# A change to a kernel

A Trainium2 kernel in raw Bass. Each change is traced through the code before it is run; then its result is given, and at the end why.

## The inputs

From the reference program:

~~~python
kernel_name = 'mk_decoder_preln_d1_seqx_r2_241b6b'
~~~

The reference program's inputs, by name, type and shape:

~~~text
x: float32 [8, 224, 512]
ctx_1024: float32 [8, 750, 512]
L0_attn_mask: int32 [2, 1024]
L0_attn_q_w: float32 [512, 512]
L0_attn_q_b: float32 [512]
L0_attn_k_w: float32 [512, 512]
L0_attn_k_b: float32 [512]
L0_attn_v_w: float32 [512, 512]
L0_attn_v_b: float32 [512]
L0_attn_out_w: float32 [512, 512]
L0_attn_out_b: float32 [512]
L0_xattn_Wq: float32 [512, 512]
L0_xattn_bq: float32 [512]
L0_xattn_Wkv: float32 [512, 1024]
L0_xattn_bkv: float32 [1024]
L0_xattn_Wo: float32 [512, 512]
L0_xattn_bo: float32 [512]
L0_ffn_Wr: float32 [8, 512]
L0_ffn_br: float32 [8]
L0_ffn_Wl1: float32 [8, 512, 2048]
L0_ffn_bl1: float32 [8, 2048]
L0_ffn_Wl2: float32 [8, 1024, 512]
L0_ffn_bl2: float32 [8, 512]
L0_ffn_biases_N: float32 [8]
~~~

## The kernel

This version passes the check below. Parts that the changes do not touch are left out, as marked.

~~~python
from contextlib import ExitStack
import numpy as np
import concourse.bass as bass
from concourse import mybir
F32 = mybir.dt.float32
F32R = mybir.dt.float32r
I32 = mybir.dt.int32
U32 = mybir.dt.uint32
ALU = mybir.AluOpType
ACT = mybir.ActivationFunctionType
AX = mybir.AxisListType
P = 128
BANK = 512
B, S, D = 8, 224, 512
CTX = 750
KT = D // P
HEADS, DH = 16, 32
GROUPS = HEADS // 4
QR = S // 2
CR = CTX // 6
TOK = B * S
# ... lines 22 to 24 left out
STEPS = B * GROUPS
DMA = 16
# ... lines 27 to 30 left out
    whole = rows // DMA * DMA
# ... lines 32 to 40 left out
class Core:
    def __init__(self, nc, sems, clears=False):
        self.nc = nc
        self.stack = ExitStack()
        self.lasting = sems
        self.sems = sems.semaphores
# ... lines 47 to 56 left out
    def sb(self, name, shape, dt=F32):
        return self.stack.enter_context(self.nc.sbuf_tensor(name, shape, dt))
    def bank(self, name):
        return self.stack.enter_context(self.nc.psum_tensor(name, [P, BANK], F32))
    def sem(self, name):
        self.sems.append(self.nc.alloc_semaphore(name=name))
        return self.sems[-1]
EXPERTS, HID = 8, 1024
TILES = TOK // QR
STEP_ROWS = P
MOST_STEPS = -(-TOK // STEP_ROWS)
FIRST_TILES = 12
FIRST_STEPS = 3
FIRST_ROWS = FIRST_STEPS * STEP_ROWS
SPOTS = EXPERTS * MOST_STEPS + 1
# ... lines 72 to 75 left out
HCH = 4
HC = HID // HCH
def opening_phase(nc, sems, *, x, ctx, weights, biases, q, k, v, middle, w_raw, xh, k_lin_out, k_hot_out, q_rows_out, first_qk, first_ctx, first_max, ident):
    TT = 4
    N = TT * QR
    CHUNKS = TOK // N
    TB, OB = 3, 5
    RING, VR = 3, 2
    ROWS = 4 * HEADS
    rows_p = "(t p) d -> p t d"
    m_hi, m_lo, c_in, m_b_col = middle
    names = ["wq", "wk", "wv"]
    raw_at = {"wq": 0, "wk": 1, "wv": 0, "wo": 1, "m_wk": 0, "m_wv": 1, "m_wq": 0}
    turn_at, prod_at = {}, {}
    def note(table, *key):
        table[key] = len(table)
# ... lines 92 to 98 left out
    for kk in range(KT):
        note(turn_at, "h", 0, kk)
    note(turn_at, "wq", 1)
    for ch in range(CHUNKS):
# ... lines 103 to 112 left out
    with Core(nc, sems) as c:
        grid_and_q = c.sb("z_grid", [ROWS + 4, CTX])
        lin_and_hot = c.sb("z_k_lin", [ROWS + 4, CTX])
        grid, q_rows = grid_and_q[0:ROWS, :], grid_and_q[ROWS:ROWS + 4, 0:S]
        k_lin, k_hot = lin_and_hot[0:ROWS, :], lin_and_hot[ROWS:ROWS + 4, :]
# ... lines 118 to 122 left out
        w_hi = {n: c.sb(f"p_{n}_hi", [P, KT, D], F32R) for n in names}
# ... lines 124 to 141 left out
        o_bank = [c.bank(f"p_o_bank{i}") for i in range(OB)]
        w_loaded = {n: c.sem(f"p_{n}_loaded") for n in raw_at}
# ... lines 144 to 157 left out
        t_ready = c.sem("p_t_ready")
# ... lines 159 to 162 left out
        o_free = c.sem("p_o_free")
# ... lines 164 to 171 left out
        turn = c.sem("p_turn")
# ... lines 173 to 175 left out
        with nc.Block() as block:
            @block.sync
            def _(sp):
# ... lines 179 to 189 left out
                        sp.dma_start((q if n == "wq" else k)[m, part, :, N * ch:N * ch + N], as_f32(tile[:, i, :])).then_inc(t_stored[i], DMA)
                def store_v(ch, t):
                    sp.wait_ge(o_free, prod_at["wv", ch, t] + 1)
                    sp.sem_inc(turn, 1)
                    r0 = N * ch + QR * t
                    sp.dma_start(v[r0:r0 + QR, :], v_sb[:, t % VR, :]).then_inc(v_stored[t % VR], DMA)
                def load_first():
                    for n in ("m_wv", "m_wq"):
                        sp.wait_ge(w_ready[n], KT)
                    sp.sem_inc(turn, 1)
                    for r, (q_part, k_part) in enumerate(zip(QUERY_PARTS, KEY_PARTS)):
                        rows = slice(DH * r, DH * r + DH)
                        for tile, dram, part in ((first_qk[0], q, q_part), (first_qk[1], k, k_part)):
                            sp.dma_start(as_f32(tile[rows, :, :]), dram[0, part, :, 0:S].rearrange("(h p) t -> p h t", p=DH)).then_inc(first_loaded, DMA)
                for i in range(2):
                    t0 = TT // 2 * i
                    sp.dma_start(xh[:, 0, t0:t0 + TT // 2, :], x[QR * t0:QR * t0 + N // 2, :].rearrange(rows_p, p=QR)).then_inc(x_first_loaded[i], DMA)
                sp.dma_start(w_raw[:, raw_at["wq"], 0, :], weights["wq"][0:P, :]).then_inc(w_first_loaded, DMA)
                sp.dma_start(w_raw[:, raw_at["wq"], 1:KT, :], weights["wq"][P:D, :].rearrange("(k p) n -> p k n", p=P)).then_inc(w_loaded["wq"], DMA)
                load_w("wk")
                for j, n in enumerate(("wq", "wk", "m_wk", "m_wq")):
                    sp.dma_start(b_raw[:, j, :], biases[n].rearrange("(m p) -> p m", p=P),
                                 allow_slow_non_contiguous=True).then_inc(bias_loaded, DMA)
                sp.dma_start(v_bias[:, :], biases["wv"].partition_broadcast(P)).then_inc(bias_loaded, DMA)
                load_w_behind("wv", "wq")
                for ch in range(CHUNKS):
                    for m in range(KT):
                        store_t("wq", ch, m)
                    if ch == 0:
                        load_w_behind("wo", "wk")
                    if ch == 1:
# ... lines 221 to 236 stand in the diff
                for i in range(VR):
                    sp.wait_ge(v_stored[i], CHUNKS * TT // VR * DMA)
            @block.gpsimd
            def _(pool):
                done = [0]
                def then(instruction):
                    done[0] += 1
                    instruction.then_inc(grid_step, 1)
                    pool.wait_ge(grid_step, done[0])
                def load_x(ch):
                    if ch >= 2:
                        pool.wait_ge(t_ready, turn_at["h", ch - 2, KT - 1] + 1)
                        pool.sem_inc(turn, 1)
                    pool.dma_start(xh[:, ch % 2, :, :], x[N * ch:N * ch + N, :].rearrange(rows_p, p=QR)).then_inc(x_loaded[ch % 2], DMA)
                pool.wait_ge(w_loaded["wk"], DMA)
                pool.sem_inc(turn, 1)
# ... lines 253 to 286 left out
            def _(pe):
# ... lines 288 to 351 left out
                def first_scores(hh):
# ... lines 353 to 355 left out
                    rows = slice(0, 3 * DH)
# ... lines 357 to 360 left out
                for ch in range(CHUNKS):
                    for n in ("wq", "wk"):
# ... lines 363 to 366 left out
                    for t in range(TT):
                        project("wv", ch, t)
                        if ch + 1 < CHUNKS:
                            turn_h(ch + 1, t)
                        else:
# ... lines 372 to 377 stand in the diff
                    n = turn_at[key]
                    act.wait_ge(t_ready, n + 1)
                    act.activation(hi, t_bank[n % TB][:, 0:width], ACT.Copy, scale=scale).then_inc(thi_ready, 1)
                def weight_hi(n, part):
                    at = turn_at[n, part]
                    out = w_hi[n][:, :, P * part:P * part + P] if n in BY_ROWS else w_hi[n][:, part:part + 1, :]
                    act.wait_ge(t_ready, at + 1)
                    act.activation(out, t_bank[at % TB][:, :].rearrange("p (k n) -> p k n", k=KT if n in BY_ROWS else 1),
                                   ACT.Copy, scale=QSCALE if n == "wq" else 1.0).then_inc(thi_ready, 1)
                def hidden_hi(ch, kk):
                    turned(("h", ch, kk), hT_hi[:, ch % 2, kk, :], N)
                def middle_hi(n, kk):
                    act.wait_ge(w_loaded[n], DMA)
                    act.activation(w_hi[n][:, kk, :], w_raw[:, raw_at[n], kk, :], ACT.Copy, scale=QSCALE if n == "m_wq" else 1.0).then_inc(whi_ready[n], 1)
# ... lines 392 to 428 left out
            def _(dve):
# ... lines 430 to 540 left out
def constants(nc, sems, ident):
    cleared = sems.enter_context(nc.semaphore("const_cleared"))
    with nc.Block() as block:
        @block.gpsimd
        def _(pool):
            pool.memset(ident[:, :], 0.0).then_inc(cleared, 1)
            pool.wait_ge(cleared, 1)
            pool.affine_select(out=ident[:, :], in_=ident[:, :], compare_op=ALU.not_equal, fill=1.0,
                               base=0, pattern=[[-1, P]], channel_multiplier=1)
def step_parts(first):
    rows = 3 * DH + 4
    return (first[0:rows, 0:4 * S].rearrange("p (h t) -> p h t", h=4),
            first[0:rows, 4 * S:8 * S].rearrange("p (h t) -> p h t", h=4))
def chunk_parts(second):
    n = KT * 4 * CR
    return (second[:, 0:n].rearrange("p (k n) -> p k n", k=KT), second[:, n:2 * n].rearrange("p (k n) -> p k n", k=KT))
def first_parts(first):
# ... lines 558 to 564 stand in the diff
    CU = KT + CT
    UNITS = CHUNKS * CU
    LATE = 5
# ... lines 568 to 570 left out
    SLOTS = 3
# ... lines 572 to 574 left out
    KB = KA + 4
    LIN = CTX - 2 * CR
    rows2 = "(t p) d -> p t d"
    v_parts = len(row_parts(CR))
    w_hi, w_lo, c_in, b_col = middle
# ... lines 580 to 590 left out
    turn_at, prod_at = {}, {}
    def note(table, *key):
        table[key] = len(table)
    for s in range(STEPS):
        for hh in range(4):
# ... lines 596 to 618 left out
    for kk in range(KT):
# ... lines 620 to 625 left out
    with Core(nc, sems, clears=True) as c:
# ... lines 627 to 636 left out
        k_st = c.sb("m_k_st", [KB, SLOTS, 4, S], F32R)
# ... lines 638 to 659 left out
        or_bank = c.bank("m_or_bank")
        t_bank = [c.bank(f"m_t_bank{i}") for i in range(2)]
        o_bank = [c.bank(f"m_o_bank{i}") for i in range(2)]
        cross_bank = [s_bank, *st_bank]
        cross_parts = [first_parts(first), first_parts(second)]
        cross_ready = c.sem("m_cross_ready")
        cross_done = c.sem("m_cross_done")
# ... lines 667 to 675 left out
        t_ready = c.sem("m_t_ready")
# ... lines 677 to 680 left out
        o_free = c.sem("m_o_free")
# ... lines 682 to 697 left out
        k_stored = [c.sem(f"m_k_stored{i}") for i in range(RING)]
        cv_stored = [c.sem(f"m_cv_stored{i}") for i in range(VR)]
# ... lines 700 to 705 stand in the diff
            def _(sp):
                def load_qk(s):
                    b, g, i = s // GROUPS, s % GROUPS, (s - 1) % SLOTS
                    if s > SLOTS:
                        sp.wait_ge(st_ready, 4 * (s - SLOTS + 1))
                        sp.sem_inc(turn, 1)
                    for r, (q_part, k_part) in enumerate(zip(QUERY_PARTS, KEY_PARTS)):
                        rows = slice(DH * r, DH * r + DH)
                        for tile, dram, part in ((q_at[s], q1, q_part), (k_at[s], k1, k_part)):
                            sp.dma_start(as_f32(tile[rows, :, :]), dram[g, part, :, S * b:S * b + S]
                                         .rearrange("(h p) t -> p h t", p=DH)).then_inc(qk_loaded[i], DMA)
                def load_v(s):
                    b, g, i = s // GROUPS, s % GROUPS, s % SLOTS
                    if s >= SLOTS:
                        sp.wait_ge(pv_done, s - SLOTS + 1)
                        sp.sem_inc(turn, 1)
                    sp.dma_start(v_sb[:, i, :, :], v1[S * b:S * b + S, P * g:P * g + P]
                                 .rearrange(rows2, p=QR)).then_inc(v_loaded[i], DMA)
                def store_unit(n):
                    ch, m = unit_of(n)
                    sp.wait_ge(o_free, prod_at["ctx", ch, m] + 1)
# ... lines 727 to 736 left out
                def store_x1(b):
                    sp.wait_ge(o_free, prod_at["out", b, 1] + 1)
                    sp.sem_inc(turn, 1)
                    sp.dma_start(x1[S * b:S * b + S, :].rearrange(rows2, p=QR), x_new[:, :, :]).then_inc(x1_stored, DMA)
                def store_q(b):
                    for m in range(KT):
                        sp.wait_ge(o_free, prod_at["q", b, m] + 1)
                        sp.sem_inc(turn, 1)
                        for part, tile in enumerate((qt_hi, qt_lo)):
                            sp.dma_start(q2[m, part, :, S * b:S * b + S], as_f32(tile[:, m, :])).then_inc(q_stored[m], DMA)
                def load_cross(g, tile):
                    tile_q, tile_k = first_parts(tile)
                    for r, (q_part, k_part) in enumerate(zip(QUERY_PARTS, KEY_PARTS)):
                        rows = slice(DH * r, DH * r + DH)
                        for part_of, dram, part, n in ((tile_q, q2, q_part, S), (tile_k, k2, k_part, CTX)):
                            sp.dma_start(as_f32(part_of[rows, :, :]), dram[g, part, :, 0:n].rearrange("(h p) t -> p h t", p=DH)).then_inc(first_loaded[g], DMA)
                    sp.dma_start(as_f32(tile_k[KA:KA + 4, :, :]), k_lin[g].rearrange("h r c -> r h c")).then_inc(first_loaded[g], DMA)
                    sp.dma_start(as_f32(tile_k[KA + 4:KA + 8, :, :]), k_hot).then_inc(first_loaded[g], DMA)
                    sp.dma_start(as_f32(tile_q[KA:KA + 4, :, :]), q_rows).then_inc(first_loaded[g], DMA)
                load_qk(1)
                load_v(0)
# ... lines 758 to 766 stand in the diff
                    for n in range(unit_begin[s] + 1, unit_begin[s + 1]):
                        store_unit(n)
                    if s == STEPS - 4:
# ... lines 770 to 773 left out
                        sp.sem_inc(turn, 1)
                        load_cross(0, first)
                    if s == STEPS - 2:
                        sp.wait_ge(o_ready, prod_at["ctx", CHUNKS - 2, CU - 1] + 1)
                        sp.sem_inc(turn, 1)
                        load_cross(1, second)
# ... lines 780 to 785 left out
                store_x1(B - 1)
                for n in late_units[2:5]:
# ... lines 788 to 793 stand in the diff
                    sp.wait_ge(cv_stored[i], CHUNKS * CT // VR * v_parts * DMA)
                for m in range(KT):
# ... lines 796 to 798 left out
            def _(pool):
                def load_ctx(ch):
                    if ch > 1:
                        pool.wait_ge(t_ready, turn_at["ctx", ch - 1, KT - 1] + 1)
                        pool.sem_inc(turn, 1)
                    whole = ctx[CN * ch:CN * ch + CN, :].rearrange(rows2, p=CR)
                    for a, z in row_parts(CR):
                        pool.dma_start(c_in[a:z, :, :], whole[a:z, :, :]).then_inc(ctx_loaded, DMA)
                def load_x(b):
                    if b:
                        pool.wait_ge(t_ready, turn_at["h", b - 1, KT - 1] + 1)
                        pool.sem_inc(turn, 1)
# ... lines 811 to 823 left out
                def sums(s, hh):
                    pool.wait_ge(exp_done, 4 * s + hh + 1)
                    if s:
                        pool.wait_ge(pv_done, s)
                    pool.tensor_tensor(prob_sum[:, hh, :], prob[:, hh, 0, :], prob[:, hh, 1, :], ALU.add).then_inc(sum_done, 1)
# ... lines 829 to 860 left out
            def _(pe):
# ... lines 862 to 1030 left out
                turn_h(B - 1, (2, 3))
                cross_scores(11)
                cross_scores(12)
# ... lines 1034 to 1039 stand in the diff
                    n = turn_at[key]
                    act.wait_ge(t_ready, n + 1)
                    act.activation(hi, t_bank[n % 2][:, 0:width], ACT.Copy).then_inc(thi_ready, 1)
                def minus_max(s):
                    n = turn_at["max", s]
                    act.wait_ge(t_ready, n + 1)
                    act.activation(q_at[s][KA:KB, :, :], t_bank[n % 2][0:4, 0:S].unsqueeze(1).broadcast_to([4, 4, S]),
                                   ACT.Copy, scale=-1.0).then_inc(nm_ready, 1)
# ... lines 1048 to 1051 left out
                def keys_hi(n):
                    ch, m = unit_of(n)
                    if m < KT:
# ... lines 1055 to 1058 left out
                        act.activation(kt_hi[:, kk % RING, :], o_bank[u % 2][:, 0:CN], ACT.Identity, bias=b_col[:, 0, m:m + 1]).then_inc(ohi_ready, 1)
                    elif ch + 1 < CHUNKS:
                        turned(("ctx", ch + 1, m - KT), cT_hi[(ch + 1) % 2][:, m - KT, :], CN)
                def queries_hi(b):
                    for m in range(KT):
# ... lines 1064 to 1067 left out
                        act.activation(qt_hi[:, m, :], o_bank[u % 2][:, 0:S], ACT.Identity, bias=b_col[:, 1, m:m + 1]).then_inc(ohi_ready, 1)
# ... lines 1069 to 1079 left out
                act.wait_ge(const_ready, 3)
                last_rows(0)
                for s in range(STEPS):
# ... lines 1083 to 1091 stand in the diff
                        if hh == 3:
                            if s >= 4 and s % 4 == 2:
                                queries_hi(s // 4 - 1)
# ... lines 1095 to 1101 left out
            def _(dve):
# ... lines 1103 to 1210 left out
                cross_maximum(11)
                cross_maximum(12)
# ... lines 1213 to 1219 stand in the diff
    KQ = 3 * DH
    KD = KQ + 4
    KB = KD + 4
    SLOTS = GROUPS
# ... lines 1224 to 1226 left out
    z, pick, mask, before = routing
    rows, x_row, table, table_sb = places["rows"], places["x_row"], places["table"], places["table_sb"]
    w1_raw, w2_raw, w1_hi, w1_lo = (experts[n] for n in ("w1_raw", "w2_raw", "w1_hi", "w1_lo"))
    w2_hi, xT_hi, xT_lo = experts["w2_hi"], experts["xT_hi"], experts["xT_lo"]
    GOES = {20: (0, 8), 28: (8, FIRST_TILES)}
    RANKED = {20: 3, 28: 2}
    MOST = 8
    STORING = 25
# ... lines 1235 to 1238 left out
        table[key] = len(table)
    for hh in range(4):
# ... lines 1241 to 1243 left out
        for hh in range(4):
# ... lines 1245 to 1267 left out
    with Core(nc, sems) as c:
        LOADED = 2
        (q0, k0), (q1, k1), (q2, k2) = first_parts(first), first_parts(second), first_parts(third)
        q_st = [q0, q1, q2, c.sb("a_q_st3", [KB, 4, S], F32R)]
        k_st = [k0, k1, k2, c.sb("a_k_st3", [KB, 4, CTX], F32R)]
# ... lines 1273 to 1282 left out
        row_max = c.sb("a_row_max", [QR, 2, 8])
# ... lines 1284 to 1286 left out
        w_raw = rows
# ... lines 1288 to 1329 left out
        w_hi = c.sb("a_w_hi", [P, KT, D], F32R)
# ... lines 1331 to 1333 left out
        or_bank = [c.bank(f"a_or_bank{i}") for i in range(2)]
# ... lines 1335 to 1338 left out
        const_ready = c.sem("a_const_ready")
        d_ready = c.sem("a_d_ready")
# ... lines 1341 to 1347 stand in the diff
        x_loaded = c.sem("a_x_loaded")
        xb_ready = c.sem("a_xb_ready")
# ... lines 1350 to 1371 left out
        turn = c.sem("a_turn")
# ... lines 1373 to 1379 left out
        w2hi_ready, t_ready, xhi_ready, t_free = signals["w2hi_ready"], signals["t_ready"], signals["xhi_ready"], signals["t_free"]
# ... lines 1381 to 1384 left out
        with nc.Block() as block:
            @block.sync
            def _(sp):
                def load_qk(s):
                    b, g, i = s // GROUPS, s % GROUPS, s % SLOTS
                    if s >= SLOTS:
                        sp.wait_ge(st_ready, st_at["s", s - SLOTS, 3, RP - 1] + 1)
                        sp.sem_inc(turn, 1)
                    for r, (q_part, k_part) in enumerate(zip(QUERY_PARTS, KEY_PARTS)):
                        rows = slice(DH * r, DH * r + DH)
                        sp.dma_start(as_f32(q_st[i][rows, :, :]), q[g, q_part, :, S * b:S * b + S]
                                     .rearrange("(h p) t -> p h t", p=DH)).then_inc(qk_loaded[i], DMA)
                        sp.dma_start(as_f32(k_st[i][rows, :, :]), k[g, k_part, :, CTX * b:CTX * b + CTX]
                                     .rearrange("(h p) t -> p h t", p=DH)).then_inc(qk_loaded[i], DMA)
                def load_v(s):
                    b, g, i = s // GROUPS, s % GROUPS, s % SLOTS
                    if s >= SLOTS:
                        sp.wait_ge(pv_done, s - SLOTS + 1)
                        sp.sem_inc(turn, 1)
                    tiles = v[CTX * b:CTX * b + CTX, P * g:P * g + P].rearrange("(t p) d -> p t d", p=CR)
                    for p0, p1 in row_parts(CR):
                        sp.dma_start(v_sb[p0:p1, i, :, :], tiles[p0:p1, :, :]).then_inc(v_loaded[i], DMA)
# ... lines 1407 to 1410 left out
                def store_h(b):
                    sp.wait_ge(h_ready, 2 * (b + 1))
                    sp.sem_inc(turn, 1)
                    sp.dma_start(h_out[S * b:S * b + S, :].rearrange(rows2, p=QR), xh[b % 2][:, :, :]).then_inc(h_stored, DMA)
                def load_rows(i):
                    sp.dma_start(as_f32(k_st[i][KQ:KD, :, :]), k_lin[i].rearrange("h r c -> r h c")).then_inc(rows_loaded[i], DMA)
                    sp.dma_start(as_f32(k_st[i][KD:KB, :, :]), k_hot).then_inc(rows_loaded[i], DMA)
                    sp.dma_start(as_f32(q_st[i][KQ:KD, :, :]), q_rows).then_inc(rows_loaded[i], DMA)
                def load_expert(s):
                    sp.wait_ge(st_ready, st_at["s", s, 3, RP - 1] + 1)
                    sp.sem_inc(turn, 1)
                    n = s - (STEPS - SLOTS)
                    if n < 2:
                        for q in (2 * n, 2 * n + 1):
                            for half in range(2):
                                sp.dma_start(w1_raw[:, q, :, half, :], w1[0, :, HID * half + HC * q:HID * half + HC * q + HC]
                                             .rearrange("(k p) n -> p k n", p=P)).then_inc(w1_loaded[q], DMA)
                    else:
                        for q in range(HCH):
                            sp.dma_start(w2_raw[:, q, :, :], w2[0, HC * q:HC * q + HC, :]
                                         .rearrange("(t p) d -> p t d", p=P)).then_inc(w2_loaded[q], DMA)
                load_v(0)
                for i in range(LOADED, SLOTS):
# ... lines 1434 to 1455 stand in the diff
                            sp.dma_start(own, places["zeros"][:, :]).then_inc(zeros_stored, DMA)
                        sp.dma_start(table.rearrange("(p n) c -> p (n c)", p=P), places["zeros"][:, 0:2 * SPOTS]).then_inc(zeros_stored, DMA)
# ... lines 1458 to 1463 left out
                sp.wait_ge(entries_stored, 2 * FIRST_TILES * DMA)
                sp.sem_inc(turn, 1)
                sp.dma_start(table_sb[:, 0:FIRST_STEPS, :], table.rearrange("(p n) c -> p n c", p=P)[:, 0:FIRST_STEPS, :]).then_inc(table_loaded, DMA)
# ... lines 1467 to 1472 left out
            def _(pool):
                done = [0]
                def then(instruction):
                    done[0] += 1
                    instruction.then_inc(const_step, 1)
                    pool.wait_ge(const_step, done[0])
# ... lines 1479 to 1491 left out
                def sums(s, heads=range(4)):
                    w = s % 2
                    if s >= 2 and 0 in heads:
                        pool.wait_ge(pv_done, s - 1)
                    for hh in heads:
                        pool.wait_ge(st_free, st_at["s", s, hh, 1] + 1)
                        pool.tensor_tensor(part_sum[w][:, hh, :, :], prob[w][:, hh, 0:2, :], prob[w][:, hh, 2:4, :], ALU.add).then_inc(sum_done, 1)
                        if s < STORING:
                            pool.wait_ge(st_free, st_at["s", s, hh, 2] + 1)
                            pool.wait_ge(sum_done, sums_before(s) + 2 * hh + 1)
                            pool.tensor_tensor(part_sum[w][:, hh, :, :], part_sum[w][:, hh, :, :], prob[w][:, hh, 4:6, :], ALU.add).then_inc(sum_done, 1)
# ... lines 1503 to 1534 left out
                def fetch(st):
                    pool.wait_ge(x_row_ready, st + 1)
                    pool.sem_inc(turn, 1)
                    pool.indirect_dma_start(rows[:, st, :], None, first_h,
                                            bass.IndirectOffsetOnAxis(ap=x_row[:, st:st + 1], axis=0)).then_inc(row_loaded[st], DMA)
# ... lines 1540 to 1546 left out
                then(pool.iota(row_max[:, :, 0:2], pattern=[[-QR, 2], [0, 2]], base=0, channel_multiplier=-1, **exact))
                then(pool.memset(row_max[:, :, 2:4], -1.0))
# ... lines 1549 to 1552 left out
                then(pool.memset(before[:, 0, :], 0.0))
                pool.sem_inc(const_ready, 1)
                place_constants()
# ... lines 1556 to 1564 stand in the diff
                        if s == STORING + 4:
                            store_entries(1, 0, 2)
                        if s == STEPS - 2:
# ... lines 1568 to 1583 left out
                pool.wait_ge(h_stored, FIRST_TILES // 2 * DMA)
# ... lines 1585 to 1587 left out
            def _(pe):
                def s_next(*key):
                    n = s_at[key]
                    if n >= SB:
                        pe.wait_ge(s_free, n - SB + 1)
                    return s_bank[n % SB]
                def st_next(*key):
                    n = st_at[key]
# ... lines 1596 to 1601 stand in the diff
                    if hh == 0 and n == 0:
                        uses = s // SLOTS if i < LOADED else s // SLOTS + 1
                        if uses:
# ... lines 1605 to 1615 stand in the diff
                        units = [(t * FAR, t, LIN, CTX) for t in range(2)]
                    for col, t, k0, k1 in units:
                        last = pe.matmul(bank[0:QR, col:col + k1 - k0], q_st[i][0:KD, hh, QR * t:QR * t + QR], k_st[i][0:KD, hh, k0:k1],
                                         start=(col == 0), stop=(n < 2), skip_group_check=True)
                    if n == 2:
                        last = pe.matmul(bank[0:QR, FAR - QR:FAR + QR], d_hi[0:QR, hd, 0:QR], rel_q[:, :, :].rearrange("p t n -> p (t n)"),
                                         start=False, stop=True, skip_group_check=True)
                    last.then_inc(s_ready, 1)
# ... lines 1624 to 1636 stand in the diff
                        last = pe.matmul(bank[0:CR, S * e:S * e + S], k_st[i][:, hh, CR * t:CR * t + CR], q_st[i][:, hh, :],
                                         start=(e == 0), stop=not far, skip_group_check=True)
                    if far:
                        out, r = bank[0:CR, QR:QR + S], rel_k[:, :, :].rearrange("p t n -> p (t n)")
                        last = pe.matmul(out, d_hi[0:CR, hd, 0:CR], r, start=False, stop=(hd % 2 == 1), skip_group_check=True)
                        if hd % 2 == 0:
# ... lines 1643 to 1652 stand in the diff
                def values(s):
                    i, w = s % SLOTS, s % 2
                    bank = or_bank[w]
# ... lines 1656 to 1693 left out
                def ranks(s):
                    t0, t1 = GOES[s]
# ... lines 1696 to 1755 left out
                pe.wait_ge(of_ready, STEPS)
                pe.wait_ge(row_loaded[0], DMA)
# ... lines 1758 to 1765 stand in the diff
                    n = st_at["max", s]
                    act.wait_ge(st_ready, n + 1)
# ... lines 1768 to 1786 left out
                def score_exp(s):
                    t0, t1 = GOES[s]
                    act.wait_ge(exp_in, 1 if t0 == 0 else 2)
                    act.activation(e[:, 0:t1 - t0, :], zs[:, 0:t1 - t0, :], ACT.Exp).then_inc(exp_out, 1)
                def diagonals(g, heads=range(4)):
                    if g:
                        act.wait_ge(dlo_ready, 2 * g)
                    for hd in (4 * g + hh for hh in heads):
                        if hd % 2 == 0:
                            act.activation(d_f[:, hd % 4 // 2, :], ident[:, :], ACT.Copy, scale=-slope(hd))
                        act.activation(d_hi[:, hd, :], ident[:, :], ACT.Copy, scale=-slope(hd)).then_inc(d_ready, 1)
# ... lines 1798 to 1806 left out
                for s in range(-1, STEPS):
                    for hh in range(4):
                        if s == -1 and hh == 1:
                            diagonals(3)
# ... lines 1811 to 1817 stand in the diff
                        if s == 29 and hh == 1:
                            score_exp(28)
# ... lines 1820 to 1846 left out
            def _(dve):
                done = [0]
                def then(instruction):
                    done[0] += 1
                    instruction.then_inc(chain, 1)
                    dve.wait_ge(chain, done[0])
# ... lines 1853 to 1918 left out
                def choose(b0, b1, part):
                    t0, n = 2 * b0, 2 * (b1 - b0)
# ... lines 1921 to 1928 left out
                    elif part == 1:
# ... lines 1930 to 1932 left out
                    elif part == 2:
                        then(dve.tensor_copy(top_f[:, 0:n, :], top_i[:, 0:n, :]))
                        for j in range(2):
                            last = dve.tensor_tensor(pick[j][:, tiles, :], iota_e[:, 0:n, :], top_f[:, 0:n, j].unsqueeze(2).broadcast_to(TE), ALU.is_equal)
                        then(last)
# ... lines 1938 to 1945 stand in the diff
                    n = t1 - t0
                    TE = [QR, n, EXPERTS]
                    go = 0 if t0 == 0 else 1
                    if part == 0:
# ... lines 1950 to 1952 left out
                        if t1 == FIRST_TILES:
                            then(dve.tensor_scalar(pad[:, :], bank[0:1, n * EXPERTS:n * EXPERTS + 1], float(FIRST_ROWS), -1.0, ALU.min, ALU.mult))
                            then(dve.scalar_tensor_tensor(before[0:1, t1, 0:1], pad[:, :], float(FIRST_ROWS), before[0:1, t1, 0:1], ALU.add, ALU.add))
                        dve.tensor_tensor(row[:, 0:n, :], bank[0:QR, 0:n * EXPERTS].rearrange("p (t e) -> p t e", e=EXPERTS),
                                          places["first_slot"][:, :].unsqueeze(1).broadcast_to(TE), ALU.add).then_inc(s_free, 1)
# ... lines 1958 to 1974 left out
                def weights(s, part):
                    t0, t1 = GOES[s]
# ... lines 1977 to 2095 left out
def moe_phase(nc, sems, *, routing, places, experts, signals, h, w1, w2, b1, b2, ident, out):
    N = TILES - FIRST_TILES
    TE = [QR, N, EXPERTS]
    HT = HC // P
    z, pick, mask, before = routing
    rows, x_row, table, table_sb = places["rows"], places["x_row"], places["table"], places["table_sb"]
# ... lines 2102 to 2105 left out
    with Core(nc, sems, clears=True) as c:
# ... lines 2107 to 2122 left out
        over = c.sb("d_over", [P, EXPERTS, MOST_STEPS])
# ... lines 2124 to 2160 left out
        w2hi_ready, t_ready, xhi_ready, t_free = signals["w2hi_ready"], signals["t_ready"], signals["xhi_ready"], signals["t_free"]
# ... lines 2162 to 2198 left out
        with nc.Block() as block:
            @block.sync
            def _(sp):
# ... lines 2202 to 2255 left out
            def _(pe):
                def turn(st, slot, uses):
# ... lines 2258 to 2280 left out
                def down(st, q, slot):
# ... lines 2282 to 2285 left out
                    for t in range(HT):
                        first, end = q == 0 and t == 0, q == HCH - 1 and t == HT - 1
# ... lines 2288 to 2313 left out
            def _(act):
                def turn(st, slot):
# ... lines 2316 to 2388 left out
            def _(pool):
# ... lines 2390 to 2471 left out
            def _(dve):
                def turn(st, slot):
# ... lines 2474 to 2532 left out
                def then(instruction):
                    done[0] += 1
                    instruction.then_inc(chain, 1)
                    dve.wait_ge(chain, done[0])
# ... lines 2537 to 2614 left out
def build(nc, d, out):
# ... lines 2616 to 2618 left out
    x, ctx = d["x"].rearrange(flat), d["ctx_1024"].rearrange(flat)
    q1, k1, q2 = (scratch(n, [GROUPS, 2, P, TOK]) for n in ("q1", "k1", "q2"))
    k2, v2 = scratch("k2", [GROUPS, 2, P, B * CTX]), scratch("v2", [B * CTX, D])
    v1, x1 = (scratch(n, [TOK, D]) for n in ("v1", "x1"))
    k_lin, k_hot, q_rows = scratch("k_lin", [GROUPS, 4, 4, CTX]), scratch("k_hot", [4, 4, CTX]), scratch("q_rows", [4, 4, S])
    h = scratch("h_moe", [TOK + STEP_ROWS, D])
    table = scratch("place_table", [STEP_ROWS * SPOTS, 2])
    a, c, f = "L0_attn_", "L0_xattn_", "L0_ffn_"
    with Lasting() as sems:
        ident = sems.enter_context(nc.sbuf_tensor("ident", [P, P], F32))
        constants(nc, sems, ident)
        routing = (sems.enter_context(nc.sbuf_tensor("r_z", [QR, TILES, EXPERTS], F32)),
                   [sems.enter_context(nc.sbuf_tensor(f"r_pick{j}", [QR, TILES, EXPERTS], F32)) for j in range(2)],
                   sems.enter_context(nc.sbuf_tensor("r_mask", [QR, TILES, EXPERTS], F32)),
                   sems.enter_context(nc.sbuf_tensor("r_before", [QR, TILES + 1, EXPERTS], F32)))
        row_max = sems.enter_context(nc.sbuf_tensor("m_row_max", [QR, 2, 4], F32))
        part_max = sems.enter_context(nc.sbuf_tensor("part_max", [QR, 2, 4, 2, 2], F32))
        with ExitStack() as three:
            with ExitStack() as early:
                w_raw = early.enter_context(nc.sbuf_tensor("p_w_raw", [P, 2, KT, D], F32))
                xh = early.enter_context(nc.sbuf_tensor("p_xh", [QR, 2, 4, D], F32))
            with ExitStack() as early:
                w1_raw = early.enter_context(nc.sbuf_tensor("e_w1_raw", [P, HCH, KT, 2, HC], F32))
# ... lines 2642 to 2662 stand in the diff
                      "own_row": lasting("l_own_row", [P, 1]), "first_slot": lasting("l_first_slot", [QR, EXPERTS]),
                      "iota_m": lasting("l_iota_m", [P, EXPERTS, MOST_STEPS]), "iota_s": lasting("l_iota_s", [1, MOE_STEPS, EXPERTS])}
            with ExitStack() as split:
                w1_hi, w1_lo = {}, {}
                for part, q in ((w1_hi, 0), (w1_lo, 0), (w1_hi, 1), (w1_lo, 1), (w1_hi, 2), (w1_hi, 3), (w1_lo, 2), (w1_lo, 3)):
                    part[q] = split.enter_context(nc.sbuf_tensor(f"e_w1_{'hi' if part is w1_hi else 'lo'}{q}", [P, KT, 2, HC], F32R))
                w2_hi = split.enter_context(nc.sbuf_tensor("e_w2_hi", [P, HCH, HC // P, D], F32R))
                xT_hi, xT_lo = (split.enter_context(nc.sbuf_tensor(f"e_xT_{part}", [P, 2, KT, P], F32R)) for part in ("hi", "lo"))
            experts = {"w1_raw": w1_raw, "w2_raw": w2_raw, "w1_hi": w1_hi, "w1_lo": w1_lo, "w2_hi": w2_hi, "xT_hi": xT_hi, "xT_lo": xT_lo}
            sem = lambda name: nc.alloc_semaphore(name=name)
            signals = {"w1_loaded": [sem(f"e_w1_loaded{q}") for q in range(HCH)], "w2_loaded": [sem(f"e_w2_loaded{q}") for q in range(HCH)],
# ... lines 2674 to 2680 stand in the diff
            moe_phase(nc, sems, routing=routing, places=places, experts=experts, signals=signals, h=h, ident=ident, out=out,
                      w1=d[f + "Wl1"], w2=d[f + "Wl2"], b1=d[f + "bl1"], b2=d[f + "bl2"])
def kernel(**inputs):
# ... lines 2684 to 2687 left out
    order = np.concatenate([np.arange(key, key + n) for _, n, key, _ in KEY_RUNS])
# ... lines 2689 to 2692 left out
    rows = run_bass_kernel_spmd(nc, [arrays], core_ids=[0]).results[0]["out"]
    return rows[STEP_ROWS:].reshape(B, S, D)
~~~

## The check

Each version is built for the chip and then run in the instruction-level simulator with its race detector on. The run must end, and the outputs must be finite and agree with the reference within bounds. A version can fail by a data race, a semaphore race, a deadlock, NaN or inf, wrong values, a read of memory that it has not written, or a refusal by the build. The simulator fills memory that was never written with NaN and refuses most reads of bytes that still belong to an earlier tile. The race detector takes semaphore waits and drains, with what follows from them, as order. Queue order serves between TensorE's matmuls and transposes, except in the row-tile case below; on another engine it does not order a compute instruction's write after an earlier compute instruction's read, whatever the distance. It also counts as data races, when nothing orders them, two engines on one PSUM bank and 32-partition quadrant, reads included; two matmuls from different row tiles of one tiling mode into one bank and quadrant; and two Pool instructions in which different Q7 cores both read or both write the same 16 partitions, the cores being counted from each operand's start partition. A wait on an engine's compute instruction covers its earlier compute instructions. Most reads of SBUF or PSUM bytes last written under another tensor's name are refused, padding included.

## Change 1, to the kernel above

~~~diff
--- before.py
+++ after.py
@@ -221,16 +221,16 @@
                         load_w_behind("m_wv", "wo")
                     for m in range(KT):
                         store_t("wk", ch, m)
+                    if ch == CHUNKS - 1:
+                        load_first()
+                    for t in range(TT):
+                        store_v(ch, t)
                     if ch == 0:
                         load_w_behind("m_wk", "wv")
                     if ch == 1:
                         sp.wait_ge(w_ready["m_wk"], KT)
                         sp.sem_inc(turn, 1)
                         load_w("m_wq")
-                    if ch == CHUNKS - 1:
-                        load_first()
-                    for t in range(TT):
-                        store_v(ch, t)
                 sp.wait_ge(first_loaded, 6 * DMA)
                 for i in range(RING):
                     sp.wait_ge(t_stored[i], len(range(i, 2 * CHUNKS * KT, RING)) * 2 * DMA)
@@ -372,6 +372,10 @@
                             turn_ctx(t)
                         for hh in scores_at(ch, t):
                             first_scores(hh)
+                n = len(prod_at)
+                pe.wait_ge(o_free, n - OB + 1)
+                for _ in range(8):
+                    pe.matmul(o_bank[n % OB][:, :], w_hi["wv"][:, 0, 0:P], w_hi["wv"][:, 0, :], start=True, stop=True)
             @block.scalar
             def _(act):
                 def turned(key, hi, width, scale=1.0):
@@ -558,7 +562,7 @@
     rows = 3 * DH + 8
     return (first[0:rows, 0:4 * S].rearrange("p (h t) -> p h t", h=4),
             first[0:rows, 4 * S:4 * (S + CTX)].rearrange("p (h t) -> p h t", h=4))
-def middle_phase(nc, sems, *, x, ctx, middle, biases, q1, k1, v1, k2, v2, q2, x1, k_lin, k_hot, q_rows, first, second, part_max, row_max, ident):
+def middle_phase(nc, sems, *, x, ctx, middle, biases, q1, k1, v1, k2, v2, q2, x1, k_lin, k_hot, q_rows, first, second, w_cross, w_cross_in, part_max, row_max, ident):
     CT = 4
     CN = CT * CR
     CHUNKS = B * CTX // CN
@@ -700,6 +704,7 @@
         q_stored = [c.sem(f"m_q_stored{i}") for i in range(KT)]
         x1_stored = c.sem("m_x1_stored")
         first_loaded = [c.sem(f"m_first_loaded{i}") for i in range(2)]
+        w_cross_loaded = c.sem("m_w_cross_loaded")
         turn = c.sem("m_turn")
         with nc.Block() as block:
             @block.sync
@@ -758,9 +763,17 @@
                 sp.dma_start(v_bias[:, :], biases["wv"].partition_broadcast(P)).then_inc(bias_loaded, DMA)
                 load_v(1)
                 sp.dma_start(out_bias[:, :], biases["wo"].partition_broadcast(P)).then_inc(bias_loaded, DMA)
+                load_qk(2)
                 for s in range(STEPS):
-                    if s + 2 < STEPS:
+                    if s == 0:
+                        load_qk(3)
+                    elif 1 < s < STEPS - 2:
                         load_qk(s + 2)
+                    if s == STEPS - 1:
+                        sp.wait_ge(t_ready, turn_at["ctx", CHUNKS - 1, KT - 1] + 1)
+                        sp.sem_inc(turn, 1)
+                        for kk in range(KT):
+                            sp.dma_start(w_cross[:, kk, :], w_cross_in[P * kk:P * kk + P, :]).then_inc(w_cross_loaded, DMA)
                     store_unit(unit_begin[s])
                     if s + 2 < STEPS:
                         load_v(s + 2)
@@ -788,6 +801,7 @@
                     store_unit(n)
                 store_q(B - 1)
                 sp.wait_ge(first_loaded[1], 9 * DMA)
+                sp.wait_ge(w_cross_loaded, KT * DMA)
                 for i in range(RING):
                     sp.wait_ge(k_stored[i], CHUNKS * KT // RING * 2 * DMA)
                 for i in range(VR):
@@ -1034,6 +1048,9 @@
                 project_q(B - 1)
                 for n in range(13, 16):
                     cross_scores(n)
+                pe.wait_ge(cross_done, 14)
+                for _ in range(10):
+                    pe.matmul(cross_bank[16 % 3][:, :], w_hi["wq"][:, 0, 0:P], w_hi["wq"][:, 0, :], start=True, stop=True)
             @block.scalar
             def _(act):
                 def turned(key, hi, width):
@@ -1083,9 +1100,11 @@
                     for hh in range(4):
                         if s == 0 and hh:
                             last_rows(hh)
+                        if s < 2 and hh == 0:
+                            minus_max(s)
                         if unit_at(s, hh) is not None:
                             keys_hi(unit_at(s, hh))
-                        if hh == 0:
+                        if s > 1 and hh == 0:
                             minus_max(s)
                         if hh == 0 and s >= 4 and s % 4 == 1:
                             root(s // 4 - 1)
@@ -1213,7 +1232,7 @@
                 queries_lo(B - 1)
                 for n in range(13, 16):
                     cross_maximum(n)
-def cross_phase(nc, sems, *, q, k, v, x1, k_lin, k_hot, q_rows, first, second, third, w_out, b_out, w_route, b_route, choice_bias, x2, h_out, own_rows, first_h, routing, places, experts, signals, part_max, w1, w2, ident):
+def cross_phase(nc, sems, *, q, k, v, x1, k_lin, k_hot, q_rows, first, second, third, b_out, w_route, b_route, choice_bias, x2, h_out, own_rows, first_h, routing, places, experts, signals, part_max, w1, w2, ident):
     NK, RP = CTX // CR, 3
     LIN = (NK - 2) * CR
     FAR = CTX - LIN
@@ -1341,7 +1360,6 @@
         dlo_ready = c.sem("a_dlo_ready")
         qk_loaded = [c.sem(f"a_qk_loaded{i}") for i in range(SLOTS)]
         v_loaded = [c.sem(f"a_v_loaded{i}") for i in range(SLOTS)]
-        w_loaded = c.sem("a_w_loaded")
         wr_loaded = c.sem("a_wr_loaded")
         small_loaded = c.sem("a_small_loaded")
         bias_loaded = c.sem("a_bias_loaded")
@@ -1434,22 +1452,19 @@
                     load_rows(i)
                     load_qk(i)
                     load_v(i - 1)
-                for s in (SLOTS, SLOTS + 1):
-                    load_qk(s)
-                    load_v(s - 1)
                 sp.dma_start(wr_raw[:, :], w_route).then_inc(wr_loaded, DMA)
-                sp.dma_start(w_raw[:, :, :], w_out.rearrange("(k p) n -> p k n", p=P)).then_inc(w_loaded, DMA)
-                for s in range(2, STEPS):
+                for s in range(STEPS):
                     if s + SLOTS < STEPS:
                         load_qk(s + SLOTS)
                         load_v(s + SLOTS - 1)
                     elif s + SLOTS == STEPS:
                         load_v(STEPS - 1)
-                    if s == 2:
+                    if s == 3:
                         sp.dma_start(out_bias[:, :], b_out.partition_broadcast(P)).then_inc(bias_loaded, DMA)
+                    if s == 5:
                         sp.dma_start(r_bias[:, :], b_route.partition_broadcast(QR)).then_inc(small_loaded, DMA)
                         sp.dma_start(c_bias[:, :], choice_bias.partition_broadcast(QR)).then_inc(small_loaded, DMA)
-                    if s == SLOTS:
+                    if s == 12:
                         sp.wait_ge(zeros_ready, 1)
                         sp.sem_inc(turn, 1)
                         for own in own_rows:
@@ -1556,9 +1571,10 @@
                 sums(0)
                 for s in range(STEPS):
                     if s >= 4 and s % 4 == 0:
-                        sums(s + 1, range(0, 2))
+                        heads = 1 if s + 1 < STORING else 2
+                        sums(s + 1, range(0, heads))
                         split_o(s - 1)
-                        sums(s + 1, range(2, 4))
+                        sums(s + 1, range(heads, 4))
                     else:
                         if s + 1 < STEPS - 1:
                             sums(s + 1)
@@ -1596,6 +1612,12 @@
                     if n >= SB:
                         pe.wait_ge(st_free, n - SB + 1)
                     return st_bank[n % SB]
+                def keep_clock(bank, n):
+                    for _ in range(n):
+                        pe.matmul(bank[:, :], w_hi[:, 0, 0:P], w_hi[:, 0, :], start=True, stop=True)
+                def keep_clock_early(bank, n, s):
+                    for _ in range(n):
+                        pe.matmul(bank[:, 0:LIN], k_st[s][0:KD, 0, 0:P], k_st[s][0:KD, 0, 0:LIN], start=True, stop=True)
                 def first_scores(s, hh, n):
                     i = s % SLOTS
                     hd = i * 4 + hh
@@ -1605,11 +1627,13 @@
                             pe.wait_ge(qk_loaded[i], uses * (6 * DMA))
                         if LOADED <= s < SLOTS:
                             pe.wait_ge(rows_loaded[s], 3 * DMA)
+                    bank = s_next("s", s, hh, n)
                     if s == 0 and n == 2:
+                        if hh == 0:
+                            keep_clock_early(bank, 4, 0)
                         pe.wait_ge(rest_ready, 1)
                     if s < SLOTS and n == 2:
                         pe.wait_ge(d_ready, hd + 1)
-                    bank = s_next("s", s, hh, n)
                     if n < 2:
                         units = [(0, n, 0, LIN)]
                     else:
@@ -1624,13 +1648,15 @@
                 def second_scores(s, hh, u):
                     i = s % SLOTS
                     hd = i * 4 + hh
+                    bank = st_next("s", s, hh, u)
                     if hh == 0 and u == 0:
+                        if s < 2:
+                            keep_clock_early(bank, 3, s)
                         pe.wait_ge(st_free, st_at["max", s] + 1)
                     if s == 0 and u == RP - 1:
                         pe.wait_ge(rest_ready, 2)
                     if s < SLOTS and u == RP - 1 and hd % 2 == 0:
                         pe.wait_ge(dlo_ready, hd // 2 + 1)
-                    bank = st_next("s", s, hh, u)
                     far = u == RP - 1
                     for e in range(2):
                         t = 2 * u + e
@@ -1643,10 +1669,14 @@
                             last = pe.matmul(out, d_lo[0:CR, hd // 2, 0:CR], r, start=False, stop=True, skip_group_check=True)
                     last.then_inc(st_ready, 1)
                 def turn_max(s):
+                    bank = st_next("max", s)
+                    if s < 2:
+                        keep_clock_early(bank, 6 - 3 * s, s)
+                    elif s == 31:
+                        keep_clock(bank, 4)
                     pe.wait_ge(max_ready, s + 1)
                     if s == 0:
                         pe.wait_ge(rel_ready, 3)
-                    bank = st_next("max", s)
                     for t in range(2):
                         last = pe.transpose(bank[0:8, QR * t:QR * t + QR], row_max[:, t, :], ident[0:QR, 0:QR])
                     last.then_inc(st_ready, 1)
@@ -1758,8 +1788,10 @@
                 for kk in range(KT):
                     last = pe.transpose(or_bank[1][:, P * kk:P * kk + P], rows[:, 0, P * kk:P * kk + P], ident[:, :])
                 last.then_inc(t_ready, 1)
+                keep_clock(or_bank[0], 10)
                 turn_h(B - 1)
                 route(B - 1)
+                keep_clock(or_bank[0], 8)
             @block.scalar
             def _(act):
                 def query_rows(s):
@@ -1811,7 +1843,6 @@
                         if s == 3:
                             if hh == 0:
                                 act.wait_ge(dlo_ready, HEADS // 2)
-                                act.wait_ge(w_loaded, DMA)
                             act.activation(w_hi[:, hh, :], w_raw[:, hh, :], ACT.Copy).then_inc(whi_ready, 1)
                         if s == 23 and hh == 1:
                             score_exp(20)
@@ -1938,8 +1969,13 @@
                     elif part == 3:
                         then(dve.tensor_tensor(mask[:, tiles, :], pick[0][:, tiles, :], pick[1][:, tiles, :], ALU.add))
                     else:
-                        for t in range(t0, t0 + n):
-                            then(dve.tensor_tensor(before[:, t + 1, :], before[:, t, :], mask[:, t, :], ALU.add))
+                        if t0 + n <= FIRST_TILES:
+                            for t in range(t0, t0 + n):
+                                last = dve.tensor_reduce(before[:, t + 1, :], mask[:, 0:t + 1, :].rearrange("p t e -> p e t"), AX.X, ALU.add)
+                            then(last)
+                        else:
+                            for t in range(t0, t0 + n):
+                                then(dve.tensor_tensor(before[:, t + 1, :], before[:, t, :], mask[:, t, :], ALU.add))
                         dve.sem_inc(chosen, 1)
                 def slots(s, part):
                     t0, t1 = GOES[s]
@@ -2642,21 +2678,27 @@
                 w2_raw = early.enter_context(nc.sbuf_tensor("e_w2_raw", [P, HCH, HC // P, D], F32))
             first = three.enter_context(nc.sbuf_tensor("first", [P, 2 * KT * D], F32R))
             second = three.enter_context(nc.sbuf_tensor("second", [P, 2 * KT * D], F32R))
+            with ExitStack() as early:
+                early.enter_context(nc.sbuf_tensor("third_space", [P, 2 * KT * D], F32))
+                l_rows = early.enter_context(nc.sbuf_tensor("l_rows", [P, 4, D], F32))
             with ExitStack() as both:
                 kept = lambda name, shape, dt=F32: both.enter_context(nc.sbuf_tensor(name, shape, dt))
-                middle = ({n: kept(f"m_{n}_hi", [P, KT, D], F32R) for n in ("wk", "wv", "wo", "wq")},
-                          {n: kept(f"m_{n}_lo", [P, KT, D], F32R) for n in ("wk", "wv", "wo", "wq")},
-                          kept("m_c_in", [CR, 4, D]), kept("m_b_col", [P, 2, KT]))
+                wide = lambda name: kept(f"m_{name}", [P, KT, D], F32R)
+                m_hi = {n: wide(n + "_hi") for n in ("wk", "wv")}
+                c_in = kept("m_c_in", [CR, 4, D])
+                m_hi.update({n: wide(n + "_hi") for n in ("wo", "wq")})
+                middle = (m_hi, {n: wide(n + "_lo") for n in ("wk", "wv", "wo", "wq")}, c_in, kept("m_b_col", [P, 2, KT]))
                 opening_phase(nc, sems, x=x, ctx=ctx, ident=ident, middle=middle, w_raw=w_raw, xh=xh, q=q1, k=k1, v=v1, first_qk=step_parts(first), first_ctx=chunk_parts(second), first_max=row_max, k_lin_out=k_lin, k_hot_out=k_hot, q_rows_out=q_rows,
                               weights={"wq": d[a + "q_w"], "wk": d[a + "k_w"], "wv": d[a + "v_w"], "wo": d[a + "out_w"],
                                        "m_wk": d[c + "Wkv"][:, 0:D], "m_wv": d[c + "Wkv"][:, D:2 * D], "m_wq": d[c + "Wq"]},
                               biases={"wq": d[a + "q_b"], "wk": d[a + "k_b"], "wv": d[a + "v_b"], "m_wk": d[c + "bkv"][0:D], "m_wq": d[c + "bq"]})
                 middle_phase(nc, sems, x=x, ctx=ctx, ident=ident, middle=middle, q1=q1, k1=k1, v1=v1, k2=k2, v2=v2, q2=q2, x1=x1,
                              part_max=part_max, row_max=row_max, k_lin=k_lin, k_hot=k_hot, q_rows=q_rows, first=first, second=second,
-                             biases={"wv": d[c + "bkv"][D:2 * D], "wo": d[a + "out_b"]})
+                             w_cross=l_rows, w_cross_in=d[c + "Wo"], biases={"wv": d[c + "bkv"][D:2 * D], "wo": d[a + "out_b"]})
             third = three.enter_context(nc.sbuf_tensor("third", [P, 2 * KT * D], F32R))
+            three.enter_context(nc.sbuf_tensor("l_rows_space", [P, 4, D], F32))
             lasting = lambda name, shape, dt=F32: three.enter_context(nc.sbuf_tensor(name, shape, dt))
-            places = {"table": table, "rows": lasting("l_rows", [P, 4, D]), "x_row": lasting("l_x_row", [P, 2], U32),
+            places = {"table": table, "rows": l_rows, "x_row": lasting("l_x_row", [P, 2], U32),
                       "table_sb": lasting("l_table", [P, SPOTS, 2]), "zeros": lasting("l_zeros", [P, D]),
                       "ones": lasting("l_ones", [QR, P]), "earlier": lasting("l_earlier", [QR, QR]),
                       "lower": lasting("l_lower", [P, EXPERTS + 1, EXPERTS]), "token": lasting("l_token", [QR, TILES]),
@@ -2674,7 +2716,7 @@
                        "x_loaded": [sem(f"e_x_loaded{i}") for i in range(2)], "w1hi_ready": sem("e_w1hi_ready"),
                        "w1_ready": sem("e_w1_ready"), "x_row_ready": sem("e_x_row_ready"),
                        "w2hi_ready": sem("e_w2hi_ready"), "t_ready": sem("e_t_ready"), "xhi_ready": sem("e_xhi_ready"), "t_free": sem("e_t_free")}
-            cross_phase(nc, sems, q=q2, k=k2, v=v2, x1=x1, part_max=part_max, k_lin=k_lin, k_hot=k_hot, q_rows=q_rows, first=first, second=second, third=third, w_out=d[c + "Wo"], b_out=d[c + "bo"],
+            cross_phase(nc, sems, q=q2, k=k2, v=v2, x1=x1, part_max=part_max, k_lin=k_lin, k_hot=k_hot, q_rows=q_rows, first=first, second=second, third=third, b_out=d[c + "bo"],
                         w_route=d[f + "Wr"], b_route=d[f + "br"], choice_bias=d[f + "biases_N"], x2=out[STEP_ROWS:STEP_ROWS + TOK, :], h_out=h[STEP_ROWS:STEP_ROWS + TOK, :],
                         own_rows=[t[0:STEP_ROWS, :] for t in (h, out)], first_h=h[0:STEP_ROWS + QR * FIRST_TILES, :], routing=routing, places=places,
                         experts=experts, signals=signals, w1=d[f + "Wl1"], w2=d[f + "Wl2"], ident=ident)
~~~

### Trace

1. Hunks in order.
 - Opening, sync queue: `load_first` and the `store_v` loop move above the `m_wk` and `m_wq` loads.
 - Opening, PE: 8 filler matmuls into `o_bank[n % OB]`.
 - `middle_phase` signature gains `w_cross`, `w_cross_in`; new semaphore `w_cross_loaded`.
 - Middle, sync: `load_qk(2)` and `load_qk(3)` are issued one step earlier; at s=31 four DMAs fill `w_cross`; one wait at the end.
 - Middle, PE: 10 filler matmuls into `cross_bank[16 % 3]`. Middle, ACT: `minus_max` goes before `keys_hi` for s<2.
 - Cross: the `w_out` load, `w_loaded` and its ACT wait go; the pre-loop loads fold into the loop; bias loads move to s=3 and 5, zeros to s=12.
 - Cross, Pool: the split of `sums` around `split_o` changes. Cross, PE: fillers, with `s_next`/`st_next` called earlier. Cross, DVE: `before` by `tensor_reduce`.
 - Build: `l_rows` is placed early, `m_c_in` moves, `l_rows_space` holds the place.

2. Opening loads. TOK=1792, N=448, CHUNKS=4. At ch=0 the order becomes stores of `wk`, four `store_v(0,t)`, then `m_wk`. At ch=1 it is `store_v(1,t)`, the wait on `w_ready["m_wk"]`, then `m_wq`. At ch=3 `load_first` still precedes `store_v` and still waits for `m_wv` and `m_wq`, both requested by ch=1. Could `store_v(0,3)` need `m_wk`? It waits for `o_free` of a `wv` product, which uses `w_hi["wv"]`. An ACT call of `middle_hi("m_wk", ...)` placed before work of that chunk would close a circle; the ACT loop is left out. No circle shows in the printed lines.

3. Opening filler. `n = len(prod_at)` is the next product index; the bank's last user was n-5, and `o_free >= n-4` is its release, the same count as `prod_at[...] + 1` in the stores. Operands are [128,128] and [128,512] of `w_hi["wv"]`, giving 512 fp32, one bank. The wv projections before it on PE already read that tensor. Nothing reads the result.

4. Placement of `l_rows`. Per partition, `third_space` is 2*4*512*4 = 16384 B and `l_rows` 8192 B, so it lies at 16384..24576 past the end of `second`. In `both`: `m_wk_hi` 0..8192, `m_wv_hi` ..16384, `m_c_in` 16384..24576. It overlays `c_in` exactly, and neither wide neighbour. Afterwards `third` takes 16384 and `l_rows_space` the next 8192, so later `lasting` tensors do not overlap it. `w1_raw` (32768) plus `w2_raw` (16384) end at 49152, where `third` ends and `l_rows` begins: no overlap.

5. Is `c_in` dead when `w_cross` is filled? The sync queue waits for `t_ready >= turn_at["ctx", 11, 3] + 1` (CHUNKS=6000/500=12). That is the last transpose of the last ctx chunk. `load_ctx` uses the same form of wait before overwriting `c_in`. The PE's increment covers its earlier transposes, and each transpose needed its DMA landed. So both earlier reads and writes are ordered. At s=30 the queue has already waited for a product of unit (10,7), the unit on which `keys_hi` handles `("ctx", 11, 3)`; the new wait adds no circle.

6. Does cross read the right bytes, under the right name? `rows` is `l_rows`, `w_raw = rows`, and ACT reads `w_raw[:, hh, :]`. The four DMAs write `[:, kk, :]` from rows P*kk, the old layout. The name written is the name read. The removed wait is replaced by `sp.wait_ge(w_cross_loaded, KT * DMA)`, 64, before the middle block ends. All 128 partitions are written.

7. Middle `load_qk`. Before: 1; then s=0:2, s=1:3, s=2:4 up to s=29:31. After: 1, 2; s=0:3; s=2..29: 4..31. Slots (s-1)%3 give 0,1,2 for the first three, all fresh, and the wait starts at s=4, with `st_ready >= 8`. Every step is loaded once.

8. `minus_max` first for s<2. It increments `nm_ready`, not `thi_ready` or `ohi_ready`, so those orders hold. Suspicion: DVE may want `keys_hi(3)` before it delivers the maximum of step 1. The DVE and PE loops are left out; step 0's maximum comes from the opening. The visible lines give no circle, yet this stays a risk.

9. Middle filler: 16%3=1, last user 13, `cross_done >= 14` releases it. `w_hi["wq"]` is in `m_hi`. The banks or, t×2, o×2 and three cross banks make eight.

10. Cross sync loop. s=0 gives `load_qk(4)`, `load_v(3)`; s=1 gives 5 and 4, as before. `load_qk(7)` now precedes `out_bias`, so that waits for step 3's scores; `r_bias` waits for step 5's. Consumers belong to the output of batch 0, whose last step is 3; their exact place is left out. Zeros at s=12 precede the store of entries at steps past 20, and the table DMAs remain.

11. Pool `sums`. For s+1<25, head 0, `split_o`, heads 1..3; the tally `sums_before(s) + 2*hh + 1` depends only on head order, which is kept. s=24 gives STORING=25, so 2 heads; `split_o(s-1)` concerns older steps and does not need `sums(s+1)`.

12. Cross fillers. `keep_clock_early` uses rows 0:100 and 500 columns (LIN=4*125) of `k_st[0]` or `k_st[1]`. Those are `first` and `second`, filled with k rows 0..95 and `k_lin` rows 96..99 by `load_cross`, waited for in the middle phase. The bank is acquired first by `s_next`/`st_next`. Do the fillers' written bits spoil the sums? The real group starts with start at col 0 on 112 or 125 partitions, four quadrants; the Trainium skill's PSUM page says such a start clears the whole bank's bits over the written quadrants. The columns at 250, or at 224 in the group on 125 partitions, then overwrite. That closes it.

13. `turn_max` at s=31 uses `w_hi`, ready since s=3. At the tail `keep_clock(or_bank[0], 10)` follows `of_ready >= STEPS`, the same guard under which `or_bank[1]` is overwritten. Whether `route` touches `or_bank[0]` is in left-out lines.

14. `before`. For t0+n<=12 it becomes the sum of `mask[:,0:t+1]`, small integers, exact in fp32; `before[:,0]` is 0, so values agree. The pad goes into `before[0:1, 12, ...]`, which only the chained branch follows. Reduces write separate tiles, and `then(last)` covers the earlier ones. The mask was completed in part 3 with `then`. The view "p t e -> p e t" reduced over X gives [112,8], a legal DVE form.

15. Weighing. No fault follows from printed lines. The remaining risks are circles through unseen queue orders (steps 2, 8, 10). The riskiest new access is the `w_cross` write over `c_in`, closed by the wait on `turn_at["ctx", CHUNKS - 1, KT - 1] + 1`. The forecast is a pass.

Verdict before the run: it passes the check (chance of passing: 73 in 100).

### Result

The version passed the check.

## Why change 1 passed

A near version failed with a data race:

~~~text
RaceCondition: Single-core race (core 0)
WRITE(e_w2_raw) without proper synchronization with prior op WRITE(l_rows) that updates a_x_loaded to 128, but this WRITE only waited on a_x_loaded >= 112 since its last clear or decrement (36 increments before that are not counted). Both are SDMA packets (numbered per (queue, engine) ring, over the whole run, in the order their producers registered them): prior is packets on SWDGE queue 0 (qPoolDynamic) engines 0,1,2,3,4,5,6,7,8,9,10,11,12,13,14,15 (#55 on engine 0); current is packets on HWDGE queue of SP (qSPDynamicHW) engines 0,1,2,3,4,5,6,7,8,9,10,11,12,13,14,15 (#886 on engine 0): differ [cut]
[cut]
~~~

From that version to this one:

~~~diff
--- before.py
+++ after.py
@@ -2680,11 +2680,13 @@
             second = three.enter_context(nc.sbuf_tensor("second", [P, 2 * KT * D], F32R))
             with ExitStack() as early:
+                early.enter_context(nc.sbuf_tensor("third_space", [P, 2 * KT * D], F32))
                 l_rows = early.enter_context(nc.sbuf_tensor("l_rows", [P, 4, D], F32))
             with ExitStack() as both:
                 kept = lambda name, shape, dt=F32: both.enter_context(nc.sbuf_tensor(name, shape, dt))
+                wide = lambda name: kept(f"m_{name}", [P, KT, D], F32R)
+                m_hi = {n: wide(n + "_hi") for n in ("wk", "wv")}
                 c_in = kept("m_c_in", [CR, 4, D])
-                middle = ({n: kept(f"m_{n}_hi", [P, KT, D], F32R) for n in ("wk", "wv", "wo", "wq")},
-                          {n: kept(f"m_{n}_lo", [P, KT, D], F32R) for n in ("wk", "wv", "wo", "wq")},
-                          c_in, kept("m_b_col", [P, 2, KT]))
+                m_hi.update({n: wide(n + "_hi") for n in ("wo", "wq")})
+                middle = (m_hi, {n: wide(n + "_lo") for n in ("wk", "wv", "wo", "wq")}, c_in, kept("m_b_col", [P, 2, KT]))
                 opening_phase(nc, sems, x=x, ctx=ctx, ident=ident, middle=middle, w_raw=w_raw, xh=xh, q=q1, k=k1, v=v1, first_qk=step_parts(first), first_ctx=chunk_parts(second), first_max=row_max, k_lin_out=k_lin, k_hot_out=k_hot, q_rows_out=q_rows,
                               weights={"wq": d[a + "q_w"], "wk": d[a + "k_w"], "wv": d[a + "v_w"], "wo": d[a + "out_w"],
@@ -2694,6 +2696,6 @@
                              part_max=part_max, row_max=row_max, k_lin=k_lin, k_hot=k_hot, q_rows=q_rows, first=first, second=second,
                              w_cross=l_rows, w_cross_in=d[c + "Wo"], biases={"wv": d[c + "bkv"][D:2 * D], "wo": d[a + "out_b"]})
+            third = three.enter_context(nc.sbuf_tensor("third", [P, 2 * KT * D], F32R))
             three.enter_context(nc.sbuf_tensor("l_rows_space", [P, 4, D], F32))
-            third = three.enter_context(nc.sbuf_tensor("third", [P, 2 * KT * D], F32R))
             lasting = lambda name, shape, dt=F32: three.enter_context(nc.sbuf_tensor(name, shape, dt))
             places = {"table": table, "rows": l_rows, "x_row": lasting("l_x_row", [P, 2], U32),
~~~

The easiest place to break was the address of `l_rows`, now allocated before the middle phase and used through the cross phase. `e_w1_raw` and `e_w2_raw` take 32768 and 16384 B per partition from the base where `first` starts, so `e_w2_raw` covers bytes 32768 to 49152.

In the near version `l_rows` came straight after `second`, at 32768 to 40960, inside `e_w2_raw`. Its message names that overlap: the SP write of `e_w2_raw` had waited only for `a_x_loaded >= 112`, while a Pool-queue write of `l_rows` brings it to 128. That SP write is likely the `w2_raw` load in `load_expert`.

Here `third_space` (16384 B) pushes `l_rows` to 49152 to 57344, past `e_w2_raw`, and `l_rows_space` after `third` reserves the same bytes. `m_wk_hi` and `m_wv_hi` now precede `m_c_in`, so the early `w_cross` DMAs fall on `m_c_in` alone. The sync queue first waits for `turn_at["ctx", CHUNKS - 1, KT - 1] + 1`, the last transpose of that input, and `sp.wait_ge(w_cross_loaded, KT * DMA)` requires all 64 before the sync queue ends the phase. The rule comes from the message: overlapping DMA writes on different queues need a wait that covers the earlier one. The addresses come from the code.

On a chip. No chip run of this version is shown, and a pass in the simulator leaves that open.

The trace in hindsight. The forecast was right. Steps 4 and 5 decided it: step 4 placed `l_rows` at the end of `e_w2_raw` (49152) and exactly over `m_c_in`, and step 5 closed the reuse of `m_c_in`. Step 12 speaks only of the score groups; the transposes in `turn_max` after the same fillers were not examined. Steps 2, 5, 8, 10, 11 and 13 rested partly on left-out lines: the ACT, DVE and PE orders, the DMA wait before the ctx transposes, the bias consumers, `split_o` and `route`. The pass settles these doubts for the simulator: no circle and no race.

To carry over. When an SBUF tensor is allocated earlier so that it can be filled in a prior phase, add up its byte range against every tensor that shares those addresses in all phases where it lives, including early-reserved load buffers such as `e_w2_raw`, and find the wait that orders each overlap.
